# Macaron block: top-1 expert feed-forward, complex state-space scan, expert feed-forward again

A Trainium2 kernel in raw Bass, and a series of changes to it. Each change is traced through the code, then its result is given.

The kernel normalises 4096 rows in eight chunks of 512, routes each row to one of eight experts, runs `ffn(1)`, then a state-space scan, then routes again and runs `ffn(2)`. In each `ffn`, Pool gathers, normalises and scatters the sorted rows in 39 tiles, Tensor multiplies split fp16 weights, Scalar applies Gelu and Vector splits operands and forms results. In the scan, every engine walks the chunks in its own Python loop: Scalar normalises rows into `uns`, Tensor transposes them and multiplies into `bank[4]`, Scalar copies that bank to `gs`, and Vector and Pool form the two halves of `mod` that Vector scans. All order between engines comes from counting semaphores such as `s_nb`, `s_un`, `s_g`, `s_gs`, `s_in` and `s_mi`, each raised once per chunk by the instruction that produces or consumes the data.

## The inputs

The reference program's inputs, by name, type and shape:

~~~text
L0_attn_u: float32 [1, 4096, 256]
L0_attn_A_real: float32 [128]
L0_attn_A_imag: float32 [128]
L0_attn_B: float32 [128, 256]
L0_attn_C: float32 [256, 128]
L0_ffn_Wr: float32 [256, 8]
L0_ffn_W1: float32 [8, 256, 1024]
L0_ffn_b1: float32 [8, 1024]
L0_ffn_W2: float32 [8, 1024, 256]
L0_ffn_b2: float32 [8, 256]
~~~

## The kernel

This version passes the check below. Parts that the changes do not touch are left out, as marked.

~~~python
from contextlib import ExitStack
import concourse.bass as bass
from concourse import mybir
F32 = mybir.dt.float32
F16 = mybir.dt.float16
BF16 = mybir.dt.bfloat16
I32 = mybir.dt.int32
U32 = mybir.dt.uint32
U8 = mybir.dt.uint8
ALU = mybir.AluOpType
ACT = mybir.ActivationFunctionType
AX = mybir.AxisListType.X
ABSMAX = bass.bass_isa.ReduceOp.absmax
P = 128
T = 4096
D = 256
DC = D // P
E = 8
F = 1024
FC = F // P
N = 128
NJ = T // P
CH = 512
CT = CH // P
NC = T // CH
NT = NJ + E - 1
LATE = 4
XS = 5
GR = 8
RING = 6
EPS = 1e-5
DT = 0.01
BIG = 8192.0
SX = 2.0 ** 10
TOP = 2.0 ** 14
HB = float(D)
EXPONENT = 0x7F800000
TINY = 1e-30
WE = DC * F
WB = 2 * WE * 2
LAG = 4
TURNS = NT // RING
AHEAD = 2
def hold(engine, held, sem, value):
    engine.wait_ge(sem, value)
    if not isinstance(value, int):
        engine.sem_inc(held, 1)
def tile(turn, k):
    turn, k = turn + k // RING, k % RING
    return turn * RING + k, k, turn
def over_tiles(engine, step):
    for k in range(RING):
        step(0, k)
    with engine.Fori(1, TURNS) as it:
        for k in range(RING):
            step(it, k)
    for k in range(NT - TURNS * RING):
        step(TURNS, k)
def chunk(turn, k):
    turn, k = turn + k // 2, k % 2
    return turn * 2 + k, k, turn
def before(q, end):
    return not isinstance(q, int) or q < end
def has(q, n):
    return not isinstance(q, int) or q >= n
class Chain:
    def __init__(self, engine, sem, held=None):
        self.engine, self.sem, self.held = engine, sem, held
        self.n = 0
        self.turns = 0
    def link(self, instruction):
        instruction.then_inc(self.sem, 1)
        self.n += 1
        hold(self.engine, self.held, self.sem, self.turns + self.n)
    def over_chunks(self, step):
        start = self.n
        step(0, 0)
        step(0, 1)
        first = self.n - start
        with self.engine.Fori(1, NC // 2 - 1) as it:
            self.turns, self.n = it * first, start
            step(it, 0)
            step(it, 1)
            assert self.n - start == first
        self.turns, self.n = 0, start + first * (NC // 2 - 1)
        step(NC // 2 - 1, 0)
        step(NC // 2 - 1, 1)
def macaron(nc, A):
    u, out = A["L0_attn_u"][0], A["out"][0]
    x1_dram = nc.dram_tensor("x_after_ffn1", [T, D], F32, kind="Internal").ap()
    rec_dram = {ph: nc.dram_tensor(f"records_{ph}", [T, 4], F32, kind="Internal").ap() for ph in (1, 2)}
    x2_dram = nc.dram_tensor("x_after_ssm", [T, D], F32, kind="Internal").ap()
    ctx = ExitStack()
    with ctx:
        def sb(name, shape, dt=F32):
            return ctx.enter_context(nc.sbuf_tensor(name, shape, dt))
        def sem(name):
            return ctx.enter_context(nc.semaphore(name))
        ARENA = 15872
# ... lines 100 to 183 left out
        bank = [ctx.enter_context(nc.psum_tensor(f"bank{k}", [P, 512], F32)) for k in range(8)]
# ... lines 185 to 220 left out
        S = {}
# ... lines 222 to 237 left out
        ENTRY = NC // 2
        def in_slot(k):
            return len(range(k, NT, RING))
        def later(it):
            return not (isinstance(it, int) and it == 0)
        def at(q, n):
            return bass.ds(q * n, n)
        def weight_parts(e, which):
            a = big[:, bass.ds(e * (2 * WB) + which * WB, WB)].bitcast(F16)
            if which == 0:
                a = a.rearrange("p (h w) -> p h w", h=2)
            else:
                a = a.rearrange("p (f h d) -> p h f d", f=FC, h=2)
            return a[:, 0], a[:, 1]
        def pool_splits(k, which):
            return {(0, 0): 0, (1, 0): 1, (1, 1): 2}.get((k, which))
        def raw(e, which):
            a = big[:, bass.ds(e * (2 * WB) + (which + LAG) * WB, WB)].bitcast(F32)
            return a if which == 0 else a.rearrange("p (f d) -> p f d", f=FC)
# ... lines 257 to 260 left out
        NPAR = 6
        block = ctx.enter_context(nc.Block())
        @block.sync
        def _(sp):
# ... lines 265 to 270 left out
            def load_x(turn, k):
                c, k, turn = chunk(turn, k)
                if has(c, 2):
                    sp.wait_ge(a_xn, c - 1)
                sp.dma_start(xc[k], u_chunks[bass.ds(c, 1)].squeeze(0)).then_inc(xload[k], 16)
            def load_weights(turn, k):
                e, k, turn = chunk(turn, k)
                for which, W in enumerate((W1, W2)):
                    sp.dma_start(big[:, bass.ds(e * (2 * WB) + (which + LAG) * WB, WB)].bitcast(F32)
                                 .rearrange("p (c f) -> p c f", c=W.shape[2]),
                                 W[bass.ds(e, 1)].squeeze(0)).then_inc(wload[2 * k + which], 16)
            def entry(turn, k):
                c = chunk(turn, k)[0]
                if before(c, NC - 1):
                    load_weights(turn, k + 1)
                if before(c, NC - 2):
                    load_x(turn, k + 2)
# ... lines 288 to 290 left out
            Chain(sp, None).over_chunks(entry)
            def load_b2(ph):
                sp.wait_ge(S[ph]["sorted_sb"], 1)
                if ph == 1:
                    sp.wait_ge(w_lo, 3 * E // 2)
                    sp.wait_ge(w_lo_dve, E // 2)
                sp.dma_start(b2b, A["L0_ffn_b2"].rearrange("e d -> (e d)").partition_broadcast(P)) \
                    .then_inc(S[ph]["b2in"], 16)
            def store_records(ph):
                sp.wait_ge(S[ph]["rec_ready"], 1)
                sp.dma_start(rec_dram[ph].rearrange("(p j) k -> p j k", p=P), records[:]).then_inc(S[ph]["rec_stored"], 16)
            store_records(1)
            load_b2(1)
# ... lines 304 to 320 left out
        def _(pool):
# ... lines 322 to 325 left out
            hold(pool, pool_held, iota_done, 3)
            def inv_std(slot, means, to, ready, n, done):
                hold(pool, pool_held, ready, n)
                chain.link(pool.tensor_tensor(to, ve[:, slot, :], mhalf[:], ALU.pow))
                pool.tensor_tensor(nb[:, slot, :], means, to, ALU.mult).then_inc(done, 1)
            def entry_std(turn, k):
                c, k, turn = chunk(turn, k)
                if has(c, 2):
                    hold(pool, pool_held, a_xn, c - 1)
                inv_std(k, nmean[:, at(c, CT)], rstd[:, at(c, CT)], a_stats, c + 1, a_nb)
            def low_parts(turn, k):
                e, k, turn = chunk(turn, k)
                for which in range(2):
                    n = pool_splits(k, which)
                    if n is None:
                        continue
                    hi, lo = weight_parts(e, which)
                    hold(pool, pool_held, w_ws, turn * 3 + n + 1)
                    pool.tensor_tensor(lo, raw(e, which), hi, ALU.subtract).then_inc(w_lo, 1)
            def entry(turn, k):
                c = chunk(turn, k)[0]
                if before(c, NC - 1):
                    entry_std(turn, k + 1)
                hold(pool, pool_held, w_max, 2 * c + 2)
                pool.partition_all_reduce(wall2[:, k, :], wmax2[:, k, :], P, ABSMAX).then_inc(w_all, 1)
                if has(c, 1):
                    low_parts(turn, k - 1)
# ... lines 353 to 358 left out
            low_parts(NC // 2 - 1, 1)
            def ffn(ph, src, dst):
                s = S[ph]
                table = src
                hold(pool, pool_held, s["sorted_sb"], 1)
                hold(pool, pool_held, s["rec_stored"], 16)
                if ph == 2:
                    for k in range(XS):
                        hold(pool, pool_held, s_store[k], 16 * len(range(k, NC, XS)))
                else:
                    hold(pool, pool_held, w_lo, 3 * E // 2)
                    hold(pool, pool_held, w_lo_dve, E // 2)
                def fetch(turn, k):
                    q, k, turn = tile(turn, k)
                    if has(q, RING):
                        hold(pool, pool_held, s["o"], q - RING + 1)
                    pool.tensor_copy(gidx[:, k, :], sorti[:, at(q, 1), 0:2].squeeze(1)).then_inc(s["gidx"], 1)
                    hold(pool, pool_held, s["gidx"], q + 1)
                    for to, source, index in ((xg[k], table, 0), (recf[:, k, :], rec_dram[ph], 1)):
                        pool.indirect_dma_start(to, None, source, bass.IndirectOffsetOnAxis(
                            ap=gidx[:, k, index:index + 1].bitcast(U32), axis=0)).then_inc(s["gath"][k], 16)
                def norm(turn, k):
                    q, k, turn = tile(turn, k)
                    if has(q, 2):
                        hold(pool, pool_held, s["turned"], q - 1)
                    hold(pool, pool_held, s["gath"][k], turn * 32 + 32)
                    pool.tensor_scalar(xng[k % 2], xg[k], recf[:, k, 0:1], recf[:, k, 1:2], ALU.add, ALU.mult) \
                        .then_inc(s["xn"], 1)
                def scatter(turn, k):
                    q, k, turn = tile(turn, k)
                    hold(pool, pool_held, s["o"], q + 1)
                    pool.tensor_copy(sidx[:, k:k + 1], sorti[:, at(q, 1), 2:3].squeeze(1)).then_inc(s["sidx"], 1)
                    hold(pool, pool_held, s["sidx"], q + 1)
                    pool.indirect_dma_start(dst, bass.IndirectOffsetOnAxis(ap=sidx[:, k:k + 1].bitcast(U32), axis=0),
                                            og[k % 2], None, bounds_check=T - 1, oob_is_err=False) \
                        .then_inc(s["scat"][k], 16)
                def step(turn, k):
                    q = tile(turn, k)[0]
                    if has(q, AHEAD):
                        norm(turn, k - AHEAD)
                    if has(q, RING):
                        scatter(turn, k - RING)
                    fetch(turn, k)
                over_tiles(pool, step)
                left = NT - TURNS * RING
                for k in range(left - AHEAD, left):
                    norm(TURNS, k)
                for k in range(left - RING, left):
                    scatter(TURNS, k)
            ffn(1, u, x1_dram)
            for c in range(-2, NC + 1):
                if 0 <= c < NC:
                    hold(pool, pool_held, s_zr, c + 1)
                    pool.tensor_tensor(aa[:, 0, :], zz[:, 0, :], back[:, 0, :], ALU.mult).then_inc(s_ar, 1)
                if c + 2 < NC:
                    n = c + 2
                    if n >= 2:
                        hold(pool, pool_held, s_un, n - 1)
                    inv_std(n % 2, nm[:, n % 2, :], rs[:, n % 2, :], s_stats, n + 1, s_nb)
                if 0 <= c + 1 < NC:
                    hold(pool, pool_held, s_gs, c + 2)
                    if c >= 0:
                        hold(pool, pool_held, s_zi, c + 1)
                    pool.tensor_tensor(mod[:, 1, :], gs, turn[:, 1, :], ALU.mult).then_inc(s_mi, 1)
                if c >= 1:
                    d = c - 1
                    if d >= 2:
                        hold(pool, pool_held, s_xn3, d - 1)
                    inv_std(2 + d % 2, nmean[:, d * CT:(d + 1) * CT], rstd[:, d * CT:(d + 1) * CT], s_st3, d + 1, s_nb3)
            ffn(2, x2_dram, out)
        @block.scalar
        def _(act):
            def normalise(slot, src, dst, scales, ready, n, done):
                hold(act, act_held, ready, n)
                for i in range(CT):
                    last = act.activation(dst[:, i, :], src[:, i, :], ACT.Identity, bias=nb[:, slot, i:i + 1],
                                          scale=scales(i))
                last.then_inc(done, 1)
            def entry_rows(turn, k):
                c, k, turn = chunk(turn, k)
                if has(c, 2):
                    hold(act, act_held, a_t, c - 1)
                normalise(k, xc[k], xnc[k], lambda i: rstd[:, bass.ds(c * CT + i, 1)], a_nb, c + 1, a_xn)
            def entry(turn, k):
# ... lines 443 to 446 left out
                if has(c, 1):
                    hold(act, act_held, a_lg, c)
                for d in range(DC):
                    last = act.copy(xtc[:, d, :], bank[2 * k + d][:])
                last.then_inc(a_xt, 1)
                hold(act, act_held, w_sc, c + 1)
                for which in range(2):
# ... lines 454 to 457 left out
                    if has(c, 2):
                        if n is None:
                            hold(act, act_held, w_lo_dve, turn)
                        else:
                            hold(act, act_held, w_lo, turn * 3 + n - 2)
                    act.activation(hi, src, ACT.Copy, scale=scale).then_inc(w_hi, 1)
# ... lines 464 to 466 left out
            Chain(act, None).over_chunks(entry)
            def ffn(ph):
                s = S[ph]
                act.wait_ge(s["diff"], 1)
                act.activation(rt[1], rt[0], ACT.Exp).then_inc(s["exps"], 1)
                act.activation(spare[:], mhalf[:, 0:1], ACT.Gelu)
                act.wait_ge(s["sorted_sb"], 1)
                act.wait_ge(inv_done, 1)
                def step(turn, k):
                    q, k, turn = tile(turn, k)
                    e = act.value_load(eid[0:1, at(q, 1)], min_val=0, max_val=E - 1)
                    for half in range(2):
                        act.wait_ge(s["m1"], q * 2 + half + 1)
                        if half == 0 and (not isinstance(q, int) or q >= 2):
                            act.wait_ge(s["hsplit"], q * 2 - 2)
                        for f in range(half * 4, half * 4 + 4):
                            src = bank[2 * (k % 2) + half][:, (f % 4) * P:(f % 4 + 1) * P]
                            last = act.activation(hb[k % 2][:, f, :], src, ACT.Gelu,
                                                  bias=b1t[:, bass.ds(e * FC + f, 1)], scale=inv1[:, bass.ds(e, 1)])
                        last.then_inc(s["gelu"], 1)
                over_tiles(act, step)
            ffn(1)
            act.activation(spare[:], mhalf[:, 0:1], ACT.Exp)
            for c in range(-2, NC + 2):
                if 0 <= c < NC:
                    act.wait_ge(s_g, c + 1)
                    if c >= 1:
                        act.wait_ge(s_mi, c)
                        act.wait_ge(s_in, c)
                    act.copy(gs, bank[4][:]).then_inc(s_gs, 1)
                if c >= 2:
                    d3 = c - 2
                    if d3 >= 2:
                        act.wait_ge(s_t3, d3 - 1)
                    normalise(2 + d3 % 2, xs[d3 % XS], xn3[d3 % 2], lambda i: rstd[:, d3 * CT + i:d3 * CT + i + 1],
                              s_nb3, d3 + 1, s_xn3)
                if 0 <= c + 1 < NC:
                    act.wait_ge(s_ut, c + 2)
                    if c >= 0:
                        act.wait_ge(s_g, c + 1)
                    for d in range(DC):
                        last = act.copy(uts[:, d, :], bank[d][:])
                    last.then_inc(s_uts, 1)
                if c >= 2:
                    act.wait_ge(s_t3, d3 + 1)
                    if d3 >= 1:
                        act.wait_ge(s_lg, d3)
                    for d in range(DC):
                        last = act.copy(xt3[:, d, :], bank[2 + d][:])
                    last.then_inc(s_xt3, 1)
                if c + 2 < NC:
                    n = c + 2
                    if n >= 2:
                        act.wait_ge(s_ut, n - 1)
                    normalise(n % 2, xs[n % XS], uns[n % 2], lambda i: rs[:, n % 2, i:i + 1], s_nb, n + 1, s_un)
            ffn(2)
        @block.vector
        def _(dve):
# ... lines 525 to 527 left out
            dve.tensor_copy(iota_r[:], iota_i[:])
            link(dve.tensor_copy(part[:], part_i[:]))
            dve.tensor_scalar(ident[:], iota_r[:], part[:], None, ALU.is_equal).then_inc(const_done, 1)
            dve.tensor_scalar(earlier[:], iota_r[:], part[:], None, ALU.is_gt)
            dve.memset(ones[:], 1.0)
            dve.memset(one[:], 1.0)
# ... lines 534 to 537 left out
            dve.wait_ge(par_t, 1)
            dve.tensor_copy(bt[:], bank[4][:, 0:DC * N].rearrange("p (c n) -> p c n", c=DC))
            dve.tensor_copy(ct[:], bank[4][:, DC * N:DC * N + D]).then_inc(par_sb, 1)
            link(dve.tensor_copy(b1t[:], bank[5][:, 0:E * FC]))
            dve.tensor_reduce(b1max[:], b1t[:].rearrange("p (e c) -> p e c", c=FC), AX, ALU.max,
                              apply_absolute_value=True).then_inc(b1_max, 1)
            def row_stats(src, k, means, done):
                for i in range(CT):
                    last = dve.bn_stats(stats[:, k, i, :], src[:, i, :])
                link(last)
                for i in range(CT):
                    last = dve.bn_aggr(mv[:, k, i, :], stats[:, k, i, :])
                link(last)
                dve.tensor_scalar(means, mv[:, k, :, 0], -1.0, None, ALU.mult)
                dve.tensor_scalar(ve[:, k, :], mv[:, k, :, 1], EPS, None, ALU.add).then_inc(done, 1)
            def entry_stats(turn, k):
                c, k, turn = chunk(turn, k)
                dve.wait_ge(xload[k], turn * 16 + 16)
                if has(c, 2):
                    dve.wait_ge(a_nb, c - 1)
                row_stats(xc[k], k, nmean[:, at(c, CT)], a_stats)
            def entry_logits(turn, k):
                c, k, turn = chunk(turn, k)
                dve.wait_ge(a_lg, c + 1)
                dve.tensor_copy(logits[:, at(c, CT), :],
                                bank[6 + k][:, 0:CT * E].rearrange("p (i e) -> p i e", e=E)).then_inc(a_lgsb, 1)
            def entry(turn, k):
                c = chunk(turn, k)[0]
# ... lines 566 to 572 left out
                if has(c, 1):
                    entry_logits(turn, k - 1)
                if k == 1:
                    hi, lo = weight_parts(c - 1, 1)
                    dve.wait_ge(w_hi, 2 * c)
                    dve.scalar_tensor_tensor(lo, raw(c - 1, 1), wscale[:, bass.ds(c * 2 - 1, 1)], hi,
                                             ALU.mult, ALU.subtract).then_inc(w_lo_dve, 1)
                two = at(c, 2)
                dve.wait_ge(w_all, c + 1)
# ... lines 582 to 586 left out
            entry_stats(0, 0)
            col = lambda k: ev[:, k:k + 1]
            link(dve.tensor_scalar(ev[:, 0:2], araw[:], DT / 2, None, ALU.mult))
            dve.tensor_scalar(col(2), col(0), -1.0, 1.0, ALU.mult, ALU.add)
            dve.tensor_scalar(col(3), col(0), 1.0, None, ALU.add)
            link(dve.tensor_tensor(col(4), col(1), col(1), ALU.mult))
            dve.scalar_tensor_tensor(col(5), col(2), col(2), col(4), ALU.mult, ALU.add)
            link(dve.scalar_tensor_tensor(col(6), col(3), col(2), col(4), ALU.mult, ALU.subtract))
            dve.reciprocal(col(7), col(5))
            link(dve.tensor_tensor(col(8), col(2), col(3), ALU.add))
            link(dve.tensor_tensor(col(9), col(8), col(1), ALU.mult))
            dve.tensor_tensor(col(10), col(6), col(7), ALU.mult)
            link(dve.tensor_tensor(col(11), col(9), col(7), ALU.mult))
            dve.tensor_scalar(col(14), col(2), col(7), DT ** 0.5, ALU.mult, ALU.mult)
            dve.tensor_scalar(col(15), col(1), col(7), DT ** 0.5, ALU.mult, ALU.mult)
            link(dve.tensor_tensor(col(16), col(10), col(10), ALU.mult))
            dve.scalar_tensor_tensor(col(12), col(11), col(11), col(16), ALU.mult, ALU.add).then_inc(rho_in, 1)
            dve.wait_ge(rho_in, 1)
            dve.wait_ge(rho_out, 1)
            dve.tensor_tensor(rho[:], col(12), col(13), ALU.mult)
            dve.tensor_scalar(turn[:, 0, 0:1], col(10), col(13), None, ALU.mult)
            link(dve.tensor_scalar(turn[:, 1, 0:1], col(11), col(13), None, ALU.mult))
            chain.over_chunks(entry)
            n = 1
            while n < CH:
                c0, s0 = turn[:, 0, 0:n], turn[:, 1, 0:n]
                cn, sn = turn[:, 0, n - 1:n], turn[:, 1, n - 1:n]
                dve.tensor_scalar(back[:, 0, 0:n], s0, sn, None, ALU.mult)
                link(dve.tensor_scalar(back[:, 1, 0:n], c0, sn, None, ALU.mult))
                dve.scalar_tensor_tensor(turn[:, 0, n:2 * n], c0, cn, back[:, 0, 0:n], ALU.mult, ALU.subtract)
                link(dve.scalar_tensor_tensor(turn[:, 1, n:2 * n], s0, cn, back[:, 1, 0:n], ALU.mult, ALU.add))
                n *= 2
            entry_logits(NC // 2 - 1, 1)
            dve.wait_ge(a_lgsb, NC)
            def readout():
                tmp = aa
                dve.tensor_scalar(tmp[:, 0, :], turn[:, 1, :], col(15), None, ALU.mult)
                link(dve.tensor_scalar(tmp[:, 1, :], turn[:, 0, :], col(15), None, ALU.mult))
                dve.scalar_tensor_tensor(back[:, 0, :], turn[:, 0, :], col(14), tmp[:, 0, :], ALU.mult, ALU.subtract)
                dve.scalar_tensor_tensor(back[:, 1, :], turn[:, 1, :], col(14), tmp[:, 1, :], ALU.mult, ALU.add)
                link(dve.memset(state[:], 0.0))
            def product_scales():
                dve.wait_ge(b1_all, 1)
                w2x = lambda t, k: t[:, 0:2 * E].rearrange("p (e k) -> p k e", k=2)[:, k, :]
                link(dve.scalar_tensor_tensor(hpow[:], w2x(wall, 0), HB, b1all[:], ALU.mult, ALU.add))
                link(dve.tensor_scalar(hpow[:].bitcast(I32), hpow[:].bitcast(I32), EXPONENT, None, ALU.bitwise_and))
                link(dve.reciprocal(hscale[:], hpow[:]))
                dve.tensor_scalar(hscale[:], hscale[:], TOP, None, ALU.mult)
                dve.tensor_scalar(inv1[:], w2x(wpow, 0), 1.0 / (TOP * SX), None, ALU.mult)
                link(dve.tensor_scalar(hpow[:], hpow[:], 1.0 / TOP, None, ALU.mult))
                dve.scalar_tensor_tensor(inv2[:], w2x(wpow, 1), 1.0 / TOP, hpow[:], ALU.mult, ALU.mult) \
                    .then_inc(inv_done, 1)
            def route(ph):
                s = S[ph]
                je = lambda a: a.rearrange("p (j e) -> p j e", e=E)
                ej = lambda a: a.rearrange("p (e j) -> p e j", e=E)
# ... lines 643 to 655 left out
                dve.tensor_tensor(swap(onehot), rev[:].unsqueeze(1).to_broadcast([P, NJ, E]), over_e(first),
                                  ALU.is_equal).then_inc(s["onehot"], 1)
                dve.tensor_tensor(je(rt[0]), logits[:], over_e(top), ALU.subtract).then_inc(s["diff"], 1)
                if ph == 1:
                    product_scales()
                dve.wait_ge(s["exps"], 1)
# ... lines 662 to 665 left out
                link(dve.tensor_tensor_scan(rt[4], one[:].to_broadcast([P, E * NJ]), bank[5][:, 256:512], 0.0,
                                            ALU.mult, ALU.add))
                dve.tensor_tensor(rt[2], rt[4], bank[5][:, 256:512], ALU.subtract)
                ends = ej(rt[4])[:, :, NJ - 1]
                cnt, tiles, tend, shift = small(0), small(1), small(2), small(3)
                dve.tensor_tensor(cnt[:, 1:E], ends[:, 1:E], ends[:, 0:E - 1], ALU.subtract)
                link(dve.tensor_copy(cnt[:, 0:1], ends[:, 0:1]))
                link(dve.tensor_scalar(tiles.bitcast(I32), cnt, float(P - 1), None, ALU.add))
                link(dve.tensor_scalar(tend.bitcast(I32), tiles.bitcast(I32), 7, None, ALU.arith_shift_right))
                link(dve.tensor_copy(tiles, tend.bitcast(I32)))
                link(dve.tensor_tensor_scan(tend, one[:].to_broadcast([P, E]), tiles, 0.0, ALU.mult, ALU.add))
                link(dve.tensor_tensor(tiles, tend, tiles, ALU.subtract))
                link(dve.tensor_tensor(cnt, ends, cnt, ALU.subtract))
                link(dve.scalar_tensor_tensor(shift, tiles, float(P), cnt, ALU.mult, ALU.subtract))
                link(dve.tensor_tensor(rt[2], rt[2], bank[5][:, 0:256], ALU.add))
                link(dve.tensor_tensor(ej(rt[2]), ej(rt[2]), shift.unsqueeze(2).to_broadcast([P, E, NJ]), ALU.add))
# ... lines 682 to 694 left out
                dve.tensor_tensor(sval[:, :, 0, :], q1, tile_start[:].unsqueeze(2).to_broadcast([P, NJ, NT]), ALU.mult)
                dve.tensor_scalar(sval[:, :, 1, :], q1, part[:], None, ALU.mult).then_inc(s["pos"], 1)
                for g in range(NJ // GR):
                    rows = slice(GR * g, GR * g + GR)
# ... lines 699 to 708 left out
                start, place = bank[4][:, 0:NT], bank[4][:, NT:2 * NT]
                token, column = view(12928, NT), view(13056, NT)
                link(dve.tensor_copy(token, start))
                dve.tensor_scalar(column, start, BIG, 1.0 / P, ALU.add, ALU.mult)
                link(dve.tensor_tensor(token, token, place, ALU.add))
                dve.tensor_scalar(sorti[:, :, 0], token, BIG, float(T - 1), ALU.add, ALU.min)
                dve.scalar_tensor_tensor(sorti[:, :, 1], place, float(NJ), column, ALU.mult, ALU.add)
                dve.tensor_scalar(sorti[:, :, 2], token, BIG, None, ALU.add).then_inc(s["sorted_sb"], 1)
            def ffn(ph):
                s = S[ph]
                dve.wait_ge(s["sorted_sb"], 1)
                if ph == 1:
                    readout()
                dve.wait_ge(s["b2in"], 16)
                def expert(q):
                    return dve.value_load(eid[0:1, at(q, 1)], min_val=0, max_val=E - 1)
                def split_x(turn, k):
                    q, k, turn = tile(turn, k)
                    dve.wait_ge(s["turned"], q + 1)
                    if has(q, 2):
                        dve.wait_ge(s["m1"], q * 2 - 2)
                    src = bank[6 + k % 2][:, 0:DC * P].rearrange("p (c t) -> p c t", c=DC)
                    dve.tensor_scalar(xts[k % 2][:, 0], src, SX, None, ALU.mult).then_inc(s["xt_hi"], 1)
                    dve.wait_ge(s["xt_hi"], q + 1)
                    dve.scalar_tensor_tensor(xts[k % 2][:, 1], src, SX, xts[k % 2][:, 0], ALU.mult, ALU.subtract) \
                        .then_inc(s["xt"], 1)
                def split_h(turn, k):
                    q, k, turn = tile(turn, k)
                    e = expert(q)
                    if has(q, 2):
                        dve.wait_ge(s["m2"], q - 1)
                    for half in range(2):
                        f = slice(4 * half, 4 * half + 4)
                        dve.wait_ge(s["gelu"], q * 2 + half + 1)
                        sc = hscale[:, bass.ds(e, 1)]
                        dve.tensor_scalar(hs[k % 2][:, 0, f, :], hb[k % 2][:, f, :], sc, None, ALU.mult) \
                            .then_inc(s["h_hi"], 1)
                        dve.wait_ge(s["h_hi"], q * 2 + half + 1)
                        dve.scalar_tensor_tensor(hs[k % 2][:, 1, f, :], hb[k % 2][:, f, :], sc,
                                                 hs[k % 2][:, 0, f, :], ALU.mult, ALU.subtract).then_inc(s["hsplit"], 1)
                def result(turn, k):
                    _, before_k, before_turn = tile(turn, k - 2)
                    q, k, turn = tile(turn, k)
                    e = expert(q)
                    dve.wait_ge(s["m2"], q + 1)
                    if has(q, 2):
                        dve.wait_ge(s["scat"][before_k], before_turn * 16 + 16)
                    o, acc = og[k % 2], bank[4 + k % 2]
                    i2 = inv2[:, bass.ds(e, 1)]
                    dve.scalar_tensor_tensor(o, acc[:, D:2 * D], i2, b2b[:, bass.ds(e * D, D)], ALU.mult, ALU.add) \
                        .then_inc(s["o_chain"], 1)
                    dve.wait_ge(s["o_chain"], q * 2 + 1)
                    dve.scalar_tensor_tensor(o, acc[:, 0:D], i2, o, ALU.mult, ALU.add).then_inc(s["o_chain"], 1)
                    dve.wait_ge(s["o_chain"], q * 2 + 2)
                    dve.scalar_tensor_tensor(o, o, recf[:, k, 2:3], xg[k], ALU.mult, ALU.add).then_inc(s["o"], 1)
                def step(turn, k):
                    q = tile(turn, k)[0]
                    if not isinstance(q, int) or q + 2 < NT:
                        split_x(turn, k + 2)
                    if not isinstance(q, int) or q + 1 < NT:
                        split_h(turn, k + 1)
                    result(turn, k)
                split_x(0, 0)
                split_x(0, 1)
                split_h(0, 0)
                over_tiles(dve, step)
            route(1)
            ffn(1)
            for c in range(-2, NC + LATE):
                if c >= LATE:
                    b = c - LATE
                    dve.wait_ge(s_lg, b + 1)
                    dve.tensor_copy(logits[:, b * CT:(b + 1) * CT, :],
                                    bank[5][:, 0:CT * E].rearrange("p (i e) -> p i e", e=E)).then_inc(s_lgsb, 1)
                if 0 <= c < NC:
                    dve.wait_ge(s_gs, c + 1)
                    dve.tensor_tensor(mod[:, 0, :], gs, turn[:, 0, :], ALU.mult).then_inc(s_in, 1)
                    dve.wait_ge(s_in, c + 1)
                    dve.tensor_tensor_scan(zz[:, 0, :], rho[:].to_broadcast([P, CH]), mod[:, 0, :], state[:, 0:1],
                                           ALU.mult, ALU.add).then_inc(s_zr, 1)
                    dve.wait_ge(s_mi, c + 1)
                    dve.tensor_tensor_scan(zz[:, 1, :], rho[:].to_broadcast([P, CH]), mod[:, 1, :],
                                           state[:, 1:2], ALU.mult, ALU.add).then_inc(s_zi, 1)
                    dve.wait_ge(s_zr, c + 1)
                    dve.wait_ge(s_zi, c + 1)
                    zr, zi = zz[:, 0, CH - 1:CH], zz[:, 1, CH - 1:CH]
                    cl, sl = turn[:, 0, CH - 1:CH], turn[:, 1, CH - 1:CH]
                    dve.tensor_tensor(ev[:, 20:21], zi, sl, ALU.mult)
                    dve.tensor_tensor(ev[:, 21:22], zr, sl, ALU.mult)
                    link(dve.tensor_tensor(aa[:, 1, :], zz[:, 1, :], back[:, 1, :], ALU.mult))
                    dve.scalar_tensor_tensor(state[:, 0:1], zr, cl, ev[:, 20:21], ALU.mult, ALU.add)
                    dve.scalar_tensor_tensor(state[:, 1:2], zi, cl, ev[:, 21:22], ALU.mult, ALU.subtract)
                    if c >= 2:
                        dve.wait_ge(s_y, c - 1)
                    dve.wait_ge(s_ar, c + 1)
                    dve.tensor_tensor(hr[c % 2], aa[:, 0, :], aa[:, 1, :], ALU.add).then_inc(s_hr, 1)
                    dve.wait_ge(s_hr, c + 1)
                if c + 2 < NC:
                    n = c + 2
                    dve.wait_ge(sx[n % XS], 16 * (n // XS) + 16)
                    if n >= 2:
                        dve.wait_ge(s_nb, n - 1)
                    row_stats(xs[n % XS], n % 2, nm[:, n % 2, :], s_stats)
                if 1 <= c <= NC:
                    b = c - 1
# ... lines 814 to 821 left out
                    row_stats(xs[b % XS], 2 + b % 2, nmean[:, b * CT:(b + 1) * CT], s_st3)
            dve.wait_ge(s_lgsb, NC)
            route(2)
            ffn(2)
        @block.tensor
        def _(pe):
            pe.wait_ge(const_done, 1)
            pe.wait_ge(par_in, 16 * NPAR)
            for c in range(DC):
                pe.transpose(bank[4][:, c * N:(c + 1) * N], braw[:, c * P:(c + 1) * P], ident[:])
                pe.transpose(bank[4][:, DC * N + c * P:DC * N + (c + 1) * P], craw[:, c, :], ident[:])
            pe.transpose(bank[5][:, 0:E * FC], b1raw, ident[0:E * FC, 0:E * FC]).then_inc(par_t, 1)
            def turn_rows(src, banks, done):
                for d in range(DC):
                    for i in range(CT):
                        last = pe.transpose(banks[d][:, i * P:(i + 1) * P], src[:, i, d * P:(d + 1) * P], ident[:])
                last.then_inc(done, 1)
            def route_logits(src, dst, done):
                for i in range(CT):
                    for d in range(DC):
                        last = pe.matmul(dst[:, i * E:(i + 1) * E], src[:, d, i * P:(i + 1) * P], wr[:, d, :],
                                         start=(d == 0), stop=(d == DC - 1))
                last.then_inc(done, 1)
            def entry(turn, k):
# ... lines 846 to 851 left out
                if has(c, 2):
                    pe.wait_ge(a_lgsb, c - 1)
                route_logits(xtc, bank[6 + k][:, 0:CT * E], a_lg)
            Chain(pe, None).over_chunks(entry)
            def route(ph):
                s = S[ph]
                onehot = rt[3][:, 0:E * NJ // 2].bitcast(BF16)
                pe.wait_ge(s["onehot"], 1)
                pe.matmul(bank[5][:, 0:256], earlier[:], onehot, start=True, stop=True)
                pe.matmul(bank[5][:, 256:512], ones[:], onehot, start=True, stop=True).then_inc(s["counts"], 1)
                pe.wait_ge(s["pos"], 1)
                for g in range(NJ // GR):
                    pe.wait_ge(s["row"], g + 1)
                    for i in range(GR):
                        j = GR * g + i
                        last = pe.matmul(bank[4][:, 0:2 * NT], onerow[:, j, :], sval[:, j, :, :].rearrange("p a b -> p (a b)"),
                                         start=(j == 0), stop=(j == NJ - 1))
                    last.then_inc(s["rowused"], 1)
                pe.wait_ge(s["sorted_sb"], 1)
            def ffn(ph):
                s = S[ph]
                def turn_tile(turn, k):
                    q, k, turn = tile(turn, k)
                    pe.wait_ge(s["xn"], q + 1)
                    if has(q, 2):
                        pe.wait_ge(s["xt"], q - 1)
                    for d in range(DC):
                        last = pe.transpose(bank[6 + k % 2][:, d * P:(d + 1) * P], xng[k % 2][:, d * P:(d + 1) * P],
                                            ident[:])
                    last.then_inc(s["turned"], 1)
                def expert(q):
                    e = pe.value_load(eid[0:1, at(q, 1)], min_val=0, max_val=E - 1)
                    return pe.snap(e * (2 * WB))
                def product1(turn, k, w):
                    q, k, turn = tile(turn, k)
                    pe.wait_ge(s["xt"], q + 1)
                    for half in range(2):
# ... lines 889 to 891 left out
                        for f in range(4 * half, 4 * half + 4):
                            weights = [big[:, bass.ds(w + 2 * (wpart * WE + d * F + f * P), 2 * P)].bitcast(F16)
                                       for wpart in range(2) for d in range(DC)]
                            for block_of in weights:
                                pe.lower_ap(block_of, for_matmul_weights=True)
                            n = 0
                            for wpart in range(2):
                                for d in range(DC):
                                    for xpart in range(2 - wpart):
                                        last = pe.matmul(acc[:, (f % 4) * P:(f % 4 + 1) * P], weights[wpart * DC + d],
                                                         xts[k % 2][:, xpart, d, :], start=(n == 0), stop=(n == 5))
                                        n += 1
# ... lines 904 to 919 left out
                def step(turn, k):
                    q = tile(turn, k)[0]
                    w = expert(q)
                    if not isinstance(q, int) or q + 1 < NT:
                        w_next = expert(q + 1)
                    if not isinstance(q, int) or q + 2 < NT:
                        turn_tile(turn, k + 2)
                    if not isinstance(q, int) or q + 1 < NT:
                        product1(turn, k + 1, w_next)
                    product2(turn, k, w)
                turn_tile(0, 0)
                turn_tile(0, 1)
                product1(0, 0, expert(0))
                over_tiles(pe, step)
            route(1)
            ffn(1)
            for c in range(-1, NC + 3):
                if 0 <= c < NC:
                    pe.wait_ge(s_uts, c + 1)
                    if c >= 1:
                        pe.wait_ge(s_gs, c)
                    for d in range(DC):
                        last = pe.matmul(bank[4][:], bt[:, d, :], uts[:, d, :], start=(d == 0), stop=(d == DC - 1))
                    last.then_inc(s_g, 1)
                if c >= 3:
                    b = c - 3
                    pe.wait_ge(s_xt3, b + 1)
                    if b >= 1:
                        pe.wait_ge(s_lgsb, b)
                    route_logits(xt3, bank[5][:, 0:CT * E], s_lg)
                if c + 1 < NC:
                    n = c + 1
                    pe.wait_ge(s_un, n + 1)
                    if n >= 1:
                        pe.wait_ge(s_uts, n)
                    turn_rows(uns[n % 2], bank[0:2], s_ut)
                if 2 <= c < NC + 2:
                    b = c - 2
                    pe.wait_ge(s_xn3, b + 1)
                    if b >= 1:
                        pe.wait_ge(s_xt3, b)
                    turn_rows(xn3[b % 2], bank[2:4], s_t3)
                if 1 <= c <= NC:
                    b = c - 1
                    pe.wait_ge(s_hr, b + 1)
                    if b >= 1:
                        pe.wait_ge(s_x2, b)
                    for i in range(CT):
                        last = pe.matmul(bank[6 + i // 2][:, (i % 2) * D:(i % 2 + 1) * D],
                                         hr[b % 2][:, i * P:(i + 1) * P], ct[:], start=True, stop=True)
                    last.then_inc(s_y, 1)
            route(2)
            ffn(2)
INPUTS = ("L0_attn_u L0_attn_A_real L0_attn_A_imag L0_attn_B L0_attn_C L0_ffn_Wr L0_ffn_W1 L0_ffn_b1 L0_ffn_W2 "
          "L0_ffn_b2").split()
def kernel(**inputs):
    import concourse.bacc as bacc
    import numpy as np
    from concourse.bass_utils import run_bass_kernel_spmd
    nc = bacc.Bacc("TRN2", target_bir_lowering=False, num_devices=1)
    arrays = {name: np.ascontiguousarray(inputs[name]) for name in INPUTS}
    aps = {name: nc.dram_tensor(name, a.shape, F32, kind="ExternalInput").ap() for name, a in arrays.items()}
    aps["out"] = nc.dram_tensor("out", (1, T, D), F32, kind="ExternalOutput").ap()
    macaron(nc, aps)
    return run_bass_kernel_spmd(nc, [arrays], core_ids=[0]).results[0]["out"]
~~~

## The check

Each version is built for the chip and then run in the instruction-level simulator with its race detector on. The run must end, and the outputs must be finite and agree with the reference within bounds. A version can fail by a data race (a PSUM bank conflict among them), a semaphore race, a deadlock, NaN or inf, wrong values, a read of memory that it has not written, or a refusal by the build. The simulator fills memory that was never written with NaN and refuses most reads of bytes that still belong to an earlier tile.

## Change 1, to the kernel above

~~~diff
--- before.py
+++ after.py
@@ -492,7 +492,6 @@
                     act.wait_ge(s_g, c + 1)
                     if c >= 1:
                         act.wait_ge(s_mi, c)
-                        act.wait_ge(s_in, c)
                     act.copy(gs, bank[4][:]).then_inc(s_gs, 1)
                 if c >= 2:
                     d3 = c - 2
@@ -937,6 +936,7 @@
                 if 0 <= c < NC:
                     pe.wait_ge(s_uts, c + 1)
                     if c >= 1:
+                        pe.wait_ge(s_in, c)
                         pe.wait_ge(s_gs, c)
                     for d in range(DC):
                         last = pe.matmul(bank[4][:], bt[:, d, :], uts[:, d, :], start=(d == 0), stop=(d == DC - 1))
~~~

The change takes the wait on `s_in` out of Scalar's code before its copy to `gs` and puts one before Tensor's matmuls into `bank[4]`. Two things are to be checked: whether Vector's read of `gs` for one chunk is ordered before Scalar's copy to `gs` for the next, and whether Tensor's wait on `s_in` is met by work that does not itself depend on the matmuls behind it.

Vector's read of `gs` for chunk `c - 1` is the product into `mod[:, 0, :]`, with `.then_inc(s_in, 1)`. The Trainium skill's PSUM page states that an increment attached to an engine instruction fires on its completion, so `s_in` at `c` means that read is over. For `c` from 1 to 7 Tensor passes `pe.wait_ge(s_in, c)`, and its last matmul then raises `s_g` to `c + 1`. Scalar's copy for chunk `c` still waits on `act.wait_ge(s_g, c + 1)`, so it follows the read. Pool's read keeps its own guard, `act.wait_ge(s_mi, c)`.

For `c = 1`, Vector's product for chunk 0 needs `s_gs` at 1, hence Scalar's copy 0, hence `s_g` at 1 from Tensor's iteration 0. Ahead of it in this loop Vector has only `row_stats` for `n = 0` and 1, without an `s_nb` wait. For later `c` the product needs `s_gs` at `c`, which rests on `s_g` at `c` from iteration `c - 1`. Vector's printed waits on Tensor ahead of it ask for at most `s_lg` at `c - 4` and `s_y` at `c - 3`, raised in iterations `c - 2` and `c - 3`. Its printed waits on Pool ask for `s_mi`, `s_ar` and `s_nb` at no more than `c - 1`, which Pool raises behind `s_gs` at no more than `c - 1`. None needs the matmuls behind the wait.

Verdict: it passes the check.

Result: the version passed the check.

## Change 2, on top of change 1

~~~diff
--- before.py
+++ after.py
@@ -410,16 +410,16 @@
                 if 0 <= c < NC:
                     hold(pool, pool_held, s_zr, c + 1)
                     pool.tensor_tensor(aa[:, 0, :], zz[:, 0, :], back[:, 0, :], ALU.mult).then_inc(s_ar, 1)
+                if 0 <= c + 1 < NC:
+                    hold(pool, pool_held, s_gs, c + 2)
+                    if c >= 0:
+                        hold(pool, pool_held, s_zi, c + 1)
+                    pool.tensor_tensor(mod[:, 1, :], gs, turn[:, 1, :], ALU.mult).then_inc(s_mi, 1)
                 if c + 2 < NC:
                     n = c + 2
                     if n >= 2:
                         hold(pool, pool_held, s_un, n - 1)
                     inv_std(n % 2, nm[:, n % 2, :], rs[:, n % 2, :], s_stats, n + 1, s_nb)
-                if 0 <= c + 1 < NC:
-                    hold(pool, pool_held, s_gs, c + 2)
-                    if c >= 0:
-                        hold(pool, pool_held, s_zi, c + 1)
-                    pool.tensor_tensor(mod[:, 1, :], gs, turn[:, 1, :], ALU.mult).then_inc(s_mi, 1)
                 if c >= 1:
                     d = c - 1
                     if d >= 2:
@@ -780,8 +780,9 @@
                     dve.tensor_copy(logits[:, b * CT:(b + 1) * CT, :],
                                     bank[5][:, 0:CT * E].rearrange("p (i e) -> p i e", e=E)).then_inc(s_lgsb, 1)
                 if 0 <= c < NC:
-                    dve.wait_ge(s_gs, c + 1)
-                    dve.tensor_tensor(mod[:, 0, :], gs, turn[:, 0, :], ALU.mult).then_inc(s_in, 1)
+                    g = bank[4]
+                    dve.wait_ge(s_g, c + 1)
+                    dve.tensor_tensor(mod[:, 0, :], g[:], turn[:, 0, :], ALU.mult).then_inc(s_in, 1)
                     dve.wait_ge(s_in, c + 1)
                     dve.tensor_tensor_scan(zz[:, 0, :], rho[:].to_broadcast([P, CH]), mod[:, 0, :], state[:, 0:1],
                                            ALU.mult, ALU.add).then_inc(s_zr, 1)
~~~

The change puts Pool's `mod[:, 1, :]` product ahead of the `inv_std` call for chunk `c + 2`, and makes Vector read `bank[4]` after `s_g` in place of `gs`. Two things are to be checked: whether Scalar and Vector never access `bank[4]` at the same time, and whether Pool's wait on `s_gs` can be met without the `s_nb` increment that now follows it.

Scalar reads the bank in `act.copy(gs, bank[4][:])` and Vector now reads it through `g = bank[4]`. Both wait for `s_g` at `c + 1`. Scalar's other wait, `act.wait_ge(s_mi, c)`, concerns chunk `c - 1`, so no line orders the two reads. The Trainium skill's PSUM page counts reads by two engines in one bank and quadrant as a collision. That is a fault on the chip, but Scalar never comes to its first copy.

Pool at `c = -2` runs `inv_std` for `n = 0`, which makes `s_nb` 1. At `c = -1` it now meets `hold(pool, pool_held, s_gs, c + 2)`, asking for `s_gs` at 1, ahead of the `inv_std` for `n = 1` that would make `s_nb` 2.

Scalar at `c = -1` copies `uts`, then calls `normalise` for `n = 1`, which asks for `s_nb` at 2. Its copy to `gs`, which raises `s_gs` to 1, stands in iteration `c = 0`. Pool waits for Scalar's `s_gs` and Scalar for Pool's `s_nb`. Vector reads `bank[4]` for chunk 0 and parks at `dve.wait_ge(s_mi, c + 1)`; Tensor parks on `s_un` at 2. The machine stands still.

Verdict: it deadlocks.

Result: the version deadlocked.

~~~text
DeadlockException: Deadlock detected!
simulate(): machine quiescent with 15 timeline(s) still parked — deadlock:
  Core 0: PL waits for ACT, ACT waits for PL.
  The program has branches, so an instruction said to be still to come may never run.
  Core 0: PL is stuck at I-821 (TensorTensor, kernel.py:417): s_gs (Sem137) is 0 and must be >= 1. ACT I-2823 (TensorCopy, kernel.py:495) would add 1, but comes 4 instruc
~~~

## Change 3, to the kernel above

This one passes the check and is taken as given; later changes start from it.

~~~diff
--- before.py
+++ after.py
@@ -410,16 +410,16 @@
                 if 0 <= c < NC:
                     hold(pool, pool_held, s_zr, c + 1)
                     pool.tensor_tensor(aa[:, 0, :], zz[:, 0, :], back[:, 0, :], ALU.mult).then_inc(s_ar, 1)
+                if 0 <= c + 1 < NC:
+                    hold(pool, pool_held, s_gs, c + 2)
+                    if c >= 0:
+                        hold(pool, pool_held, s_zi, c + 1)
+                    pool.tensor_tensor(mod[:, 1, :], gs, turn[:, 1, :], ALU.mult).then_inc(s_mi, 1)
                 if c + 2 < NC:
                     n = c + 2
                     if n >= 2:
                         hold(pool, pool_held, s_un, n - 1)
                     inv_std(n % 2, nm[:, n % 2, :], rs[:, n % 2, :], s_stats, n + 1, s_nb)
-                if 0 <= c + 1 < NC:
-                    hold(pool, pool_held, s_gs, c + 2)
-                    if c >= 0:
-                        hold(pool, pool_held, s_zi, c + 1)
-                    pool.tensor_tensor(mod[:, 1, :], gs, turn[:, 1, :], ALU.mult).then_inc(s_mi, 1)
                 if c >= 1:
                     d = c - 1
                     if d >= 2:
@@ -488,12 +488,13 @@
             ffn(1)
             act.activation(spare[:], mhalf[:, 0:1], ACT.Exp)
             for c in range(-2, NC + 2):
-                if 0 <= c < NC:
-                    act.wait_ge(s_g, c + 1)
-                    if c >= 1:
-                        act.wait_ge(s_mi, c)
-                        act.wait_ge(s_in, c)
-                    act.copy(gs, bank[4][:]).then_inc(s_gs, 1)
+                if 0 <= c + 1 < NC:
+                    act.wait_ge(s_ut, c + 2)
+                    if c >= 0:
+                        act.wait_ge(s_g, c + 1)
+                    for d in range(DC):
+                        last = act.copy(uts[:, d, :], bank[d][:])
+                    last.then_inc(s_uts, 1)
                 if c >= 2:
                     d3 = c - 2
                     if d3 >= 2:
@@ -501,12 +502,11 @@
                     normalise(2 + d3 % 2, xs[d3 % XS], xn3[d3 % 2], lambda i: rstd[:, d3 * CT + i:d3 * CT + i + 1],
                               s_nb3, d3 + 1, s_xn3)
                 if 0 <= c + 1 < NC:
-                    act.wait_ge(s_ut, c + 2)
+                    act.wait_ge(s_g, c + 2)
                     if c >= 0:
-                        act.wait_ge(s_g, c + 1)
-                    for d in range(DC):
-                        last = act.copy(uts[:, d, :], bank[d][:])
-                    last.then_inc(s_uts, 1)
+                        act.wait_ge(s_mi, c + 1)
+                        act.wait_ge(s_in, c + 1)
+                    act.copy(gs, bank[4][:]).then_inc(s_gs, 1)
                 if c >= 2:
                     act.wait_ge(s_t3, d3 + 1)
                     if d3 >= 1:
@@ -607,24 +607,20 @@
             dve.tensor_scalar(turn[:, 0, 0:1], col(10), col(13), None, ALU.mult)
             link(dve.tensor_scalar(turn[:, 1, 0:1], col(11), col(13), None, ALU.mult))
             chain.over_chunks(entry)
-            n = 1
-            while n < CH:
+            entry_logits(NC // 2 - 1, 1)
+            dve.wait_ge(a_lgsb, NC)
+            def double(n):
                 c0, s0 = turn[:, 0, 0:n], turn[:, 1, 0:n]
                 cn, sn = turn[:, 0, n - 1:n], turn[:, 1, n - 1:n]
                 dve.tensor_scalar(back[:, 0, 0:n], s0, sn, None, ALU.mult)
                 link(dve.tensor_scalar(back[:, 1, 0:n], c0, sn, None, ALU.mult))
                 dve.scalar_tensor_tensor(turn[:, 0, n:2 * n], c0, cn, back[:, 0, 0:n], ALU.mult, ALU.subtract)
                 link(dve.scalar_tensor_tensor(turn[:, 1, n:2 * n], s0, cn, back[:, 1, 0:n], ALU.mult, ALU.add))
-                n *= 2
-            entry_logits(NC // 2 - 1, 1)
-            dve.wait_ge(a_lgsb, NC)
-            def readout():
-                tmp = aa
-                dve.tensor_scalar(tmp[:, 0, :], turn[:, 1, :], col(15), None, ALU.mult)
-                link(dve.tensor_scalar(tmp[:, 1, :], turn[:, 0, :], col(15), None, ALU.mult))
-                dve.scalar_tensor_tensor(back[:, 0, :], turn[:, 0, :], col(14), tmp[:, 0, :], ALU.mult, ALU.subtract)
-                dve.scalar_tensor_tensor(back[:, 1, :], turn[:, 1, :], col(14), tmp[:, 1, :], ALU.mult, ALU.add)
-                link(dve.memset(state[:], 0.0))
+            def readout(part):
+                col_a, col_b, how = (0, 1, ALU.subtract) if part == 0 else (1, 0, ALU.add)
+                tmp = aa[:, part, :]
+                link(dve.tensor_scalar(tmp, turn[:, col_b, :], col(15), None, ALU.mult))
+                link(dve.scalar_tensor_tensor(back[:, part, :], turn[:, col_a, :], col(14), tmp, ALU.mult, how))
             def product_scales():
                 dve.wait_ge(b1_all, 1)
                 w2x = lambda t, k: t[:, 0:2 * E].rearrange("p (e k) -> p k e", k=2)[:, k, :]
@@ -718,7 +714,8 @@
                 s = S[ph]
                 dve.wait_ge(s["sorted_sb"], 1)
                 if ph == 1:
-                    readout()
+                    for n in range(5):
+                        double(2 ** n)
                 dve.wait_ge(s["b2in"], 16)
                 def expert(q):
                     return dve.value_load(eid[0:1, at(q, 1)], min_val=0, max_val=E - 1)
@@ -768,12 +765,18 @@
                     if not isinstance(q, int) or q + 1 < NT:
                         split_h(turn, k + 1)
                     result(turn, k)
+                    if ph == 1 and isinstance(q, int) and q < 6:
+                        if q < 4:
+                            double(2 ** (5 + q))
+                        else:
+                            readout(q - 4)
                 split_x(0, 0)
                 split_x(0, 1)
                 split_h(0, 0)
                 over_tiles(dve, step)
             route(1)
             ffn(1)
+            link(dve.memset(state[:], 0.0))
             for c in range(-2, NC + LATE):
                 if c >= LATE:
                     b = c - LATE
~~~

## Change 4, on top of change 3

~~~diff
--- before.py
+++ after.py
@@ -936,27 +936,21 @@
                 over_tiles(pe, step)
             route(1)
             ffn(1)
-            for c in range(-1, NC + 3):
+            for c in range(-1, NC + 2):
                 if 0 <= c < NC:
                     pe.wait_ge(s_uts, c + 1)
                     if c >= 1:
-                        pe.wait_ge(s_gs, c)
+                        pe.wait_ge(s_in, c)
                     for d in range(DC):
                         last = pe.matmul(bank[4][:], bt[:, d, :], uts[:, d, :], start=(d == 0), stop=(d == DC - 1))
                     last.then_inc(s_g, 1)
-                if c >= 3:
-                    b = c - 3
-                    pe.wait_ge(s_xt3, b + 1)
-                    if b >= 1:
-                        pe.wait_ge(s_lgsb, b)
-                    route_logits(xt3, bank[5][:, 0:CT * E], s_lg)
                 if c + 1 < NC:
                     n = c + 1
                     pe.wait_ge(s_un, n + 1)
                     if n >= 1:
                         pe.wait_ge(s_uts, n)
                     turn_rows(uns[n % 2], bank[0:2], s_ut)
-                if 2 <= c < NC + 2:
+                if c >= 2:
                     b = c - 2
                     pe.wait_ge(s_xn3, b + 1)
                     if b >= 1:
@@ -971,6 +965,12 @@
                         last = pe.matmul(bank[6 + i // 2][:, (i % 2) * D:(i % 2 + 1) * D],
                                          hr[b % 2][:, i * P:(i + 1) * P], ct[:], start=True, stop=True)
                     last.then_inc(s_y, 1)
+                if c >= 2:
+                    b = c - 2
+                    pe.wait_ge(s_xt3, b + 1)
+                    if b >= 1:
+                        pe.wait_ge(s_lgsb, b)
+                    route_logits(xt3, bank[5][:, 0:CT * E], s_lg)
             route(2)
             ffn(2)
 INPUTS = ("L0_attn_u L0_attn_A_real L0_attn_A_imag L0_attn_B L0_attn_C L0_ffn_Wr L0_ffn_W1 L0_ffn_b1 L0_ffn_W2 "
~~~

The change makes Tensor wait on `s_in` in place of `s_gs` before the `bank[4]` matmuls, and moves `route_logits` to the end of an iteration, one chunk earlier. Two things are to be checked: whether `s_in` orders Scalar's read of `bank[4]` before the next matmuls, and whether Tensor's wait on `s_xt3` can be met before its next `s_g` increment, given Scalar's program order.

Scalar's read of `bank[4]` for chunk `c - 1` is `act.copy(gs, bank[4][:])`, which raises `s_gs` to `c`. Vector's product for that chunk waits for `s_gs` at `c` and then raises `s_in` to `c`. `pe.wait_ge(s_in, c)` therefore implies that the bank has been read, and this place holds.

In the version it starts from, Scalar's iteration copies `uts`, normalises `xn3`, copies `gs` for chunk `c + 1`, and only then copies `xt3`. At `c = 2` Tensor's matmuls make `s_g` 3 and `turn_rows` for `n = 3` makes `s_ut` 4. Scalar copies `uts` and raises `s_xn3` to 1, and Tensor's next `turn_rows` makes `s_t3` 1. Scalar then stops at `act.wait_ge(s_g, c + 2)`, asking for 4.

Tensor runs the `s_y` matmuls for `b = 1` and reaches the moved block with `b = 0`: `pe.wait_ge(s_xt3, b + 1)` asks for 1. That increment stands behind Scalar's `gs` copy for chunk 3. The fourth `s_g` increment stands in Tensor's iteration 3, behind this wait. Each engine holds what the other needs, and Vector and Pool park on `s_gs` at 4.

Verdict: it deadlocks.

Result: the version deadlocked.

~~~text
DeadlockException: Deadlock detected!
simulate(): machine quiescent with 40 timeline(s) still parked — deadlock:
  core 0 I-10067: parked on DeviceAcquire { device: Engine { engine: PE, component: WAIT_STAGE }, role: OTHER, parts: DeviceParts { mask: 65535, mode: 0 } }
  core 0 I-10067: parked on SemWait { wait: SyncWait { sync_type: semaphore, id: 236, ant_name: Some("s_xt3"), wait_mode: sem_ge_imm, wait_value: Some(1), wait_reg: None }, receive_overhead_ns: 29 }
  core 0 I-10068: parked on DeviceAcquire { device: Engine { engine: PE, component: WAIT_STAGE }, role: OTHER, parts: DeviceParts { mask: 65535, mode: 0 } }
  core 0 I-10069: parked on DeviceAcquire { device: Engine { engine: PE, component: WAIT_STAGE }, role: OTHER, parts: DeviceParts { mask: 65535, mode: 0 } }
[cut]
~~~
